# A change to a kernel

A Trainium2 kernel in raw Bass. Each change is traced through the code before it is run; then its result is given, and at the end why.

## The inputs

From the reference program:

~~~python
kernel_name = 'mk_gnn_preln_d4_gnn_r8_d1b04e'
~~~

The reference program's inputs, by name, type and shape:

~~~text
x: float32 [6250, 96]
src: int32 [206250]
dst: int32 [206250]
edge_attr_32: float32 [206250, 32]
edge_attr_96: float32 [206250, 96]
L0_gnn_W1: float32 [96, 192]
L0_gnn_b1: float32 [192]
L0_gnn_W2: float32 [192, 96]
L0_gnn_b2: float32 [96]
L0_gnn_eps: float32 [1]
L1_gnn_We: float32 [32, 96]
L1_gnn_be: float32 [96]
L1_gnn_W1: float32 [96, 96]
L1_gnn_b1: float32 [96]
L1_gnn_W2: float32 [96, 96]
L1_gnn_b2: float32 [96]
L1_gnn_gamma: float32 [96]
L1_gnn_beta: float32 [96]
L2_gnn_W_in: float32 [96, 96]
L2_gnn_b_in: float32 [96]
L2_gnn_gcn_W: float32 [3, 96, 96]
L2_gnn_gcn_b: float32 [3, 96]
L2_gnn_W_out: float32 [96, 96]
L2_gnn_b_out: float32 [96]
L3_gnn_W: float32 [3, 96, 96]
L3_gnn_att_src: float32 [3, 4, 24]
L3_gnn_att_dst: float32 [3, 4, 24]
L3_gnn_bias: float32 [3, 96]
~~~

## The kernel

This version passes the check below. Parts that the changes do not touch are left out, as marked.

~~~python
import concourse.bass as bass
from concourse import mybir
from contextlib import ExitStack
def gnn_kernel(nc, x, src, dst, edge_attr_32, edge_attr_96, L0_W1, L0_b1, L0_W2, L0_b2, L0_eps,
# ... lines 5 to 11 stand in the diff
    ds = bass.ds
    P = 128
    N, D = x.shape
    E = src.shape[0]
    DE = edge_attr_32.shape[1]
    LAYERS, HEADS, C = L3_att_src.shape
    WT = D + HEADS
    NB = -(-N // P)
    Q = 4
    NG = -(-NB // Q)
    NBP = NG * Q
    FULL = N // P
    REST = N - FULL * P
    U = 8
    BT = P // HEADS
    TILES = -(-(-(-E // P) + NB) // BT) * BT
    STEPS = -(-TILES // P) * P
# ... lines 29 to 33 left out
    BG = BT // U
# ... lines 35 to 37 left out
    PARTS = 3
    EP = max(d for d in range(1, P + 1) if E % d == 0)
    EF = E // EP
    ET = -(-E // P)
    REM = E - (ET - 1) * P
    KC = -(-STEPS // P)
    WIDE = Q * P
# ... lines 45 to 56 stand in the diff
            return ctx.enter_context(nc.sbuf_tensor("sb_" + name, shape, dt))
        def sem(name):
            return ctx.enter_context(nc.semaphore(name))
        def dram(name, shape, dt):
# ... lines 61 to 67 stand in the diff
        H = sb("H", [P, NBP, D])
        ACC = sb("ACC", [P, NBP, WT])
        CUT = sb("CUT", [P, BATCHES, P + 1], bf16)
# ... lines 71 to 77 left out
        HOT = sb("HOT", [P, 8, U, P])
        G = sb("G", [P, 8, U, WT])
        EA = sb("EA", [P, 2, U * D])
        NOW = sb("NOW", [P, 2, BT], i32)
        SB = sb("SB", [P, P])
        LW = sb("LW", [P, 4, P + HEADS])
# ... lines 84 to 87 left out
        iota_row = sb("iota_row", [P, P])
        iota_col = sb("iota_col", [P, 1])
        ident = sb("ident", [P, P])
        ones = sb("ones", [P, P])
        WTS = sb("WTS", [D, 14, D])
# ... lines 93 to 97 left out
        dinv = sb("dinv", [P, NBP])
# ... lines 99 to 107 left out
        ACC_flat = ACC[:, :, :].rearrange("p b d -> p (b d)")
        G_flat = G[:, :, :, :].rearrange("p s k d -> p (s k d)")
        HOT_flat = HOT[:, :, :, :].rearrange("p s k n -> p (s k n)")
        EA_flat = EA[:, :, :].rearrange("p a b -> p (a b)")
        ST = EA_flat[:, 0:U * P // 2].bitcast(bf16).rearrange("p (k e) -> p k e", k=U)
        DL = EA_flat[:, U * P // 2:U * P // 2 + 2 * PARTS * P].rearrange("p (b a) -> p b a", b=2)
        spare = 2 * STEPS
# ... lines 115 to 130 stand in the diff
        ind = dabs = ACC_flat[:, 0:STEPS]
        first = ACC_flat[:, STEPS:2 * STEPS]
        keep = ACC_flat[:, 2 * STEPS:3 * STEPS]
        block_of = G_flat[:, STEPS:2 * STEPS]
        begins, ends, chained = (H_flat[:, n * STEPS:(n + 1) * STEPS] for n in range(3))
        starts = HOT_flat[:, 0:STEPS]
# ... lines 137 to 148 left out
        ACCF = ACC[:, :, 0:D]
# ... lines 150 to 152 left out
        sums = [ctx.enter_context(nc.psum_tensor(f"sums{j}", [P, 2, 512], f32)) for j in range(2)]
        psA, psB, psC, psD = (ctx.enter_context(nc.psum_tensor(f"ps{c}", [P, 512], f32)) for c in "ABCD")
        def row(n):
# ... lines 156 to 158 left out
        W_L0A, W_L0B, W_L0C, W_L0D, W_L11, W_L12, W_IN, W_GCN, W_OUT = 0, 1, 2, 3, 4, 5, 6, 7, 10
        W_GAT = 11
        TURNED = [W_IN, W_GCN, W_GCN + 1, W_GCN + 2, W_OUT]
# ... lines 162 to 167 stand in the diff
        rows_in, windows_in = sem("rows_in"), sem("windows_in")
        chain = sem("chain")
        var_ready, root_ready = sem("var_ready"), sem("root_ready")
        table_ready, table_stored = sem("table_ready"), sem("table_stored")
        feature_sums, feature_totals = sem("feature_sums"), sem("feature_totals")
        heads_in = sem("heads_in")
        idx_seen = sem("idx_seen")
        cuts_product, cuts_copied = sem("cuts_product"), sem("cuts_copied")
        CUTS = [(q, c) for q in range(P // BT) for c in range(0, KC, 4)]
        result_ready, out_done = sem("result_ready"), sem("out_done")
        NAMES = ["idx_ready", "attr_in0", "attr_in1", "hot_built", "rows_ready",
# ... lines 179 to 200 stand in the diff
        MOVES = {
            "sum_attr": segment | tiles,
            "sum_relu": gather | segment | attrs | {"ea_flipped": GROUPS, "ea_lifted": GROUPS,
                                                    "ea_product": 2 * GROUPS, "summed": 2 * GROUPS},
            "spread": spread,
            "attend": segment | {"idx_ready": BATCHES, "rows_ready": GROUPS, "lane_step": LANE_STEPS * BATCHES,
                                 "lane_ask": LANE_ASKS * BATCHES, "lane_reply": LANE_ASKS * BATCHES,
                                 "exponent": 2 * BATCHES, "exp_made": 2 * BATCHES}
                      | {n: GROUPS for n in ("hot_read", "st_ready", "d_product", "d_copied")},
# ... lines 210 to 222 stand in the diff
        STORED = [16] + [16 + 16 * NG * (n + 1) for n in range(LAYERS)]
        AHEAD = 3
        assert (NG - AHEAD) % 2 == 0
        def in_pairs(engine, body):
            with engine.Fori(0, NG // 2) as pair:
                body(2 * pair, 0)
                body(2 * pair + 1, 1)
            body(NG - 1, 0)
        GATHERED = {name: [sem(f"gathered{slot}_{name}") for slot in range(UN if kind != "attend" else 8)]
                    for name, kind in PLAN if "idx_ready" in MOVES[kind]}
        class Stage:
            def __init__(self, name):
                n = [a for a, _ in PLAN].index(name)
                self.base = {s: START.get(s, 0) + sum(MOVES[k].get(s, 0) for _, k in PLAN[:n]) for s in NAMES}
                self.gathered = GATHERED.get(name)
                self.end = {s: self.base[s] + MOVES[PLAN[n][1]].get(s, 0) for s in NAMES}
        def freed(t, slots):
            return t.base["seg_done"] - slots
        def firsts(k, n, engine):
            return nc.values_load_multi_w_load_instructions(
                EB[32:33, ds(k, n)], engines=(engine,), min_val=0, max_val=E - P,
                skip_runtime_bounds_check_because="the plan clips them")[1]
        def blocks(k, n, engine):
            return nc.values_load_multi_w_load_instructions(
# ... lines 247 to 253 stand in the diff
        @block.sync
        def _(sp):
            for to, of in ((src_rows, src), (dst_rows, dst)):
                sp.dma_start(to[0:ET - 1, :], of[0:(ET - 1) * P].rearrange("(r e) -> r e", e=P)).then_inc(rows_in, 16)
            sp.dma_start(src_rows[ET - 1:ET, :], src[E - P:E].unsqueeze(0)).then_inc(rows_in, 16)
            sp.dma_start(dst_rows[ET - 1:ET, P - REM:P], dst[E - REM:E].unsqueeze(0)).then_inc(rows_in, 16)
# ... lines 260 to 263 left out
            sp.dma_start(src_k[0:EP, 0:EF].bitcast(i32), src.rearrange("(p f) -> p f", p=EP)).then_inc(src_in, 16)
            sp.dma_start(X[:, 0:FULL, :], x[0:FULL * P, :].rearrange("(b p) d -> p b d", p=P)).then_inc(x_in, 16)
            sp.wait_ge(consts_done, 2)
            sp.dma_start(X[0:REST, FULL, :], x[FULL * P:N, :]).then_inc(x_in, 16)
# ... lines 268 to 294 left out
            def store_groups(t, to, of):
                by_block = to.rearrange("(b p) d -> p b d", p=P)
                with sp.Fori(0, NG) as g:
                    sp.wait_ge(SEM["taken"], g + (t.base["taken"] + 1))
                    sp.dma_start(by_block[:, ds(Q * g, Q), :], of[:, ds(Q * g, Q), :]).then_inc(table_stored, 16)
            def load_attrs(t, attr, width, freed):
                at, name = t.base[freed], SEM[freed]
                for half in range(2):
                    e = firsts(half * U, U, SP)
                    for n in range(U):
                        sp.dma_start(EA[:, half, n * width:(n + 1) * width],
                                     attr[ds(e[n], P), :]).then_inc(SEM[f"attr_in{half}"], 16)
                with sp.Fori(1, ITERS) as it:
                    e = firsts(2 * U * it, 2 * U, SP)
                    for half in range(2):
                        sp.wait_ge(name, 2 * it + (at + half - 1))
                        for n in range(U):
                            sp.dma_start(EA[:, half, n * width:(n + 1) * width],
                                         attr[ds(e[half * U + n], P), :]).then_inc(SEM[f"attr_in{half}"], 16)
            def load_tiles(t, attr):
                with sp.Fori(0, ROUNDS) as it:
                    for half in range(2):
                        e = firsts(UN * U * it + 2 * U * half, 2 * U, SP)
                        for j in range(2 * half, 2 * half + 2):
                            sp.wait_ge(SEM["seg_done"], UN * it + (freed(t, UN) + j + 1))
                            for n in range(U):
# ... lines 321 to 335 stand in the diff
            sp.wait_ge(SEM["seg_done"], Stage("L0").end["seg_done"])
            for n in range(4):
                sp.wait_ge(scattered[n], 16 * len(range(n, EF, 4)))
            load_strips(Stage("L0sum"))
            tables[0] += 1
            store_table(table, ACCF)
            sp.wait_ge(table_stored, STORED[0])
            load_attrs(Stage("L1"), edge_attr_32, DE, "ea_flipped")
            for l in range(LAYERS):
                sp.wait_ge(SEM["taken"], Stage(f"gcn{l}").base["taken"] + 1)
# ... lines 346 to 349 left out
            sp.dma_start(out[0:FULL * P, :].rearrange("(b p) d -> p b d", p=P), X[:, 0:FULL, :]).then_inc(out_done, 16)
            sp.dma_start(out[FULL * P:N, :], X[0:REST, FULL, :]).then_inc(out_done, 16)
            sp.wait_ge(out_done, 32)
        @block.gpsimd
        def _(pool):
# ... lines 355 to 373 left out
            def sums_of(t):
                with pool.Fori(0, ROUNDS) as it:
                    for pair in range(UN // 2):
                        pool.wait_ge(SEM["idx_ready"], UN // 2 * it + (t.base["idx_ready"] + pair + 1))
                        pool.sem_inc(idx_seen, 1)
                        for n in range(2 * U):
                            slot = 2 * pair + n // U
# ... lines 381 to 420 left out
        def _(act):
            act.wait_ge(zeros_ready, 1)
            for g in range(NG):
                width = WIDE if g < NG - 1 else 2 * P
                act.dma_start(counts[g, :, 0:NB, 0:width],
                              zeros[:, 0:width].unsqueeze(1).broadcast_to([P, NB, width])).then_inc(zeroed, 16)
            roots = [0]
            def root(to, of):
                roots[0] += 1
                act.wait_ge(var_ready, roots[0])
                nc.scalar.activation(to, of, ACT.Sqrt).then_inc(root_ready, 1)
            def lift(t):
                def copy(g, half):
                    act.wait_ge(SEM["flipped"], g + (t.base["flipped"] + 1))
                    act.wait_ge(SEM["made"], g + (t.base["made"] - 1))
                    nc.scalar.activation(zT[0:D, half, :], psA[0:D, :], ACT.Copy).then_inc(SEM["lifted"], 1)
                in_pairs(act, copy)
            def lift_mlp(t, halves, bias):
                def copy(g, half):
                    act.wait_ge(SEM["flipped"], g + (t.base["flipped"] + 1))
                    nc.scalar.activation(zT[0:D, half, :], psA[0:D, :], ACT.Copy).then_inc(SEM["lifted"], 1)
                    for q in range(halves):
                        act.wait_ge(SEM["hid_product"], halves * g + (t.base["hid_product"] + q + 1))
# ... lines 444 to 459 stand in the diff
                nc.scalar.activation(to, (psA, psB, psC, psD)[n % 4][:, 0:to.shape[1] * P].rearrange("p (b e) -> p b e", e=P),
                                     ACT.Copy, scale=-BIG).then_inc(cuts_copied, 1)
# ... lines 462 to 468 stand in the diff
            def lift_attrs(half, at):
                act.wait_ge(SEM["ea_flipped"], at)
                half %= 2
                nc.scalar.activation(EA[:, half, U * DE:U * DE + 2 * P], psA[:, 0:2 * P], ACT.Copy)\
# ... lines 473 to 484 left out
            relu(UN - 1, t.end["summed"])
            lift_mlp(Stage("L1mlp"), 1, 2)
            root(HOT[:, 0, 1, 0:D], HOT[:, 0, 1, 0:D])
            for name in ["in"] + [f"gcn{l}" for l in range(LAYERS)] + ["out"]:
# ... lines 489 to 496 stand in the diff
                t = Stage(f"attend{l}")
                def logits(slot, it, n):
                    act.wait_ge(SEM["hot_read"], 8 * it + (t.base["hot_read"] + n + 1))
                    act.wait_ge(SEM["d_product"], 8 * it + (t.base["d_product"] + n))
                    nc.scalar.activation(ST[:, 0:4, :], psA[:, :].rearrange("p (a b) -> p a b", a=4), ACT.Copy)
                    nc.scalar.activation(ST[:, 4:8, :], psB[:, :].rearrange("p (a b) -> p a b", a=4), ACT.Copy)\
# ... lines 503 to 505 left out
                    nc.scalar.activation(DL[:, slot // BG, slot % BG * part:(slot % BG + 1) * part],
                                         psC[:, 0:part], ACT.Copy).then_inc(SEM["d_copied"], 1)
# ... lines 508 to 526 left out
        def _(pe):
# ... lines 528 to 543 left out
            for c in range(4):
                part = ind[0:NB, c * quarter:(c + 1) * quarter]
                nc.tensor.matmul(sums[c // 2][:, c % 2, 0:quarter], edge_dv[:, :], part, start=True, stop=True)
                last = nc.tensor.matmul((psA, psB, psC, psD)[c][:, 0:quarter], ones[0:NB, :], part, start=True, stop=True)
# ... lines 548 to 572 left out
            def flip_blocks(t, g, half):
                pe.wait_ge(SEM["staged"], g + (t.base["staged"] + 1))
                pe.wait_ge(SEM["lifted"], g + t.base["lifted"])
                for q in range(Q):
                    last = nc.tensor.transpose(psA[0:D, q * P:(q + 1) * P], zb[:, half, q * D:(q + 1) * D], ident[:, :])
                last.then_inc(SEM["flipped"], 1)
            def dense_stage(t, w):
                def product(g, half):
                    pe.wait_ge(SEM["lifted"], g + (t.base["lifted"] + 1))
                    pe.wait_ge(SEM["taken"], g + (t.base["taken"] - 1))
                    for q in range(Q):
                        last = nc.tensor.matmul((psD, psC)[half][:, q * D:(q + 1) * D],
# ... lines 585 to 592 left out
            def mlp_stage(t, halves, w1, w2):
# ... lines 594 to 599 left out
                def product(g):
                    pe.wait_ge(SEM["hid_ready"], halves * g + (t.base["hid_ready"] + halves))
                    pe.wait_ge(SEM["taken"], g + t.base["taken"])
                    for q in range(Q):
                        for h in range(halves):
                            last = nc.tensor.matmul(psD[:, q * D:(q + 1) * D], hid[0:D, h, q * P:(q + 1) * P],
                                                    WTS[:, w2 + h, :], start=(h == 0), stop=(h == halves - 1))
                    last.then_inc(SEM["made"], 1)
# ... lines 608 to 615 left out
            def segment_group(t, it, unroll, n, hot, slot, width):
                bank = sums[n % 2]
                pe.wait_ge(SEM["acc_step"], unroll * U * it + (t.base["acc_step"] + U * (n - 1)))
                for k in range(U):
                    last = nc.tensor.matmul(bank[:, k // 4, k % 4 * width:(k % 4 + 1) * width],
                                            HOT[:, hot, k, :], G[:, slot, k, 0:width], start=True, stop=True)
                last.then_inc(SEM["seg_done"], 1)
            def tile_sums(t, width):
                with pe.Fori(0, ROUNDS) as it:
                    for j in range(UN):
# ... lines 626 to 672 stand in the diff
                half %= 2
                pe.wait_ge(SEM[f"attr_in{half}"], attr_at)
                pe.wait_ge(SEM["ea_lifted"], t.base["ea_lifted"] + g0)
                for q in range(2):
                    last = nc.tensor.transpose(psA[:, q * P:(q + 1) * P], EA[:, half, q * P:(q + 1) * P], ident[:, :])
                last.then_inc(SEM["ea_flipped"], 1)
# ... lines 679 to 700 left out
            for n in range(2):
                pe.wait_ge(feature_sums, 1 + n)
                nc.tensor.matmul(psB[:, n * D:(n + 1) * D], ones[:, :], HOT[:, 0, n, 0:D],
                                 start=True, stop=True).then_inc(feature_totals, 1)
            dense_stage(Stage("in"), W_IN)
# ... lines 706 to 712 stand in the diff
                t2 = Stage(f"attend{l}")
                def flip_hot(slot, it, n):
                    pe.wait_ge(SEM["hot_built"], 8 * it + (t2.base["hot_built"] + n + 1))
                    pe.wait_ge(SEM["st_ready"], 8 * it + (t2.base["st_ready"] + n))
                    for k in range(U):
                        last = nc.tensor.transpose((psA, psB)[k // 4][:, k % 4 * P:(k % 4 + 1) * P],
                                                   HOT[:, slot, k, :], ident[:, :])
                    last.then_inc(SEM["hot_read"], 1)
                def logits(it, n):
# ... lines 722 to 725 left out
                    for k in range(U):
                        last = nc.tensor.matmul(psC[:, k * part:(k + 1) * part], ST[:, k, :],
                                                DDP[:, ds(b[k], 1), :, :].rearrange("p b s h -> p (b s h)"),
                                                start=True, stop=True)
                    last.then_inc(SEM["d_product"], 1)
                def reply(it, half, n):
                    pe.wait_ge(SEM["lane_ask"], 2 * LANE_ASKS * it + (t2.base["lane_ask"] + LANE_ASKS * half + n + 1))
                    if n == 0:
                        last = nc.tensor.transpose(psD[:, 0:P], SB[:, :], ident[:, :])
                    elif n == 1:
                        last = nc.tensor.matmul(psD[:, P:2 * P + HEADS], ones[:, :], LW[:, 2, :], start=True, stop=True)
                    elif n == 2:
                        last = nc.tensor.matmul(psD[:, P:2 * P], ones[:, :], LW[:, 2, 0:P], start=True, stop=True)
                    elif n == 3:
                        last = nc.tensor.transpose(psD[:, 2 * P:3 * P], LW[:, 0, 0:P], ident[:, :])
                    else:
                        last = nc.tensor.matmul(psD[:, 3 * P:3 * P + HEADS], HOT[0:1, BG * half, 0, :],
# ... lines 743 to 787 left out
        def _(dve):
            done = [0]
            v = nc.vector
            def link(ins):
                done[0] += 1
                ins.then_inc(chain, 1)
                dve.wait_ge(chain, done[0])
# ... lines 795 to 900 left out
            def sort_step(of, to, size, gap):
# ... lines 902 to 905 left out
                if full:
                    ins, outs = grouped(of, 0, full), grouped(to, 0, full)
# ... lines 908 to 913 left out
                rest = SORTED - full
# ... lines 915 to 928 left out
                for n, (a, b, small, large) in enumerate(halves):
                    v.tensor_tensor(small, a, b, ALU.min)
                    last = v.tensor_tensor(large, a, b, ALU.max)
                    if n == len(halves) - 1:
                        link(last)
            turn = 0
            for size in (2 << n for n in range((SORTED - 1).bit_length())):
                sort_step(keys[turn], keys[1 - turn], size, 0)
                turn = 1 - turn
                gap = size // 4
                while gap:
                    sort_step(keys[turn], keys[1 - turn], 2 * gap, gap)
                    turn = 1 - turn
                    gap //= 2
# ... lines 943 to 949 stand in the diff
            v.tensor_scalar(slot_of, place_, 4, 4, left, right).then_inc(slots_ready, 1)
            dve.wait_ge(slots_ready, 1)
            dve.wait_ge(windows_in, 2 * KC * 16)
# ... lines 953 to 985 left out
            counts = [a[:, 0:TILES].rearrange("p (b t) -> p b t", t=BT) for a in (begins, ends)]
# ... lines 987 to 1027 left out
            def add_up(t, it, unroll, n, width):
                b = blocks(unroll * U * it + U * n, U, DVE)
                dve.wait_ge(SEM["seg_done"], unroll * it + (t.base["seg_done"] + n + 1))
                for k in range(U):
                    to = ACC[:, ds(b[k], 1), 0:width].squeeze(1)
# ... lines 1033 to 1035 left out
            def sum_stage(t, width, prepare, gathers=True):
# ... lines 1037 to 1044 left out
                def turn(it, slots):
                    for j in slots:
                        if j < UN - 1:
                            ready(it, j + 1)
                        else:
                            ready(it + 1, 0)
                        add_up(t, it, UN, j, width)
                        if gathers and j % 2 and len(slots) == UN:
                            sources(it + 1, j // 2)
# ... lines 1054 to 1060 left out
            def take(t, use, banks=(psD, psC), prepare=None):
                def use_group(g, half):
                    dve.wait_ge(SEM["made"], g + (t.base["made"] + 1))
                    use(g, banks[half][:, 0:Q * D].rearrange("p (b d) -> p b d", b=Q)).then_inc(SEM["taken"], 1)
                def prepare_group(g):
                    ins = prepare(g)
                    ins.then_inc(SEM["prepared"], 1)
                if not prepare:
                    v.memset(plan[:, 7:8], 0.0).then_inc(SEM["prepared"], NG)
                    in_pairs(dve, use_group)
                else:
                    for g in range(AHEAD):
                        prepare_group(g)
                    with dve.Fori(0, (NG - AHEAD) // 2) as pair:
                        for half in range(2):
                            prepare_group(2 * pair + half + AHEAD)
                            use_group(2 * pair + half, half)
# ... lines 1078 to 1101 stand in the diff
                    for n in range(2):
                        use(2 * pair + (1 + n), 1 - n, 2 * pair + n)
                        front(2 * pair + (3 + n), 1 - n, 2 * pair + (2 + n))
                for n in range(NG - 2, NG):
                    use(n, n % 2, n - 1)
                dve.wait_ge(SEM["sums_taken"], t.end["sums_taken"])
            t0 = Stage("L0")
            sum_stage(t0, D + 1, None, gathers=False)
            root(v.tensor_scalar(dinv[:, :], ACC[:, :, D], 1.0, None, ALU.add))
            link(v.reciprocal(dinv[:, :], dinv[:, :]))
# ... lines 1112 to 1119 stand in the diff
            link(v.tensor_tensor(ACCF, H[:, :, :], over_blocks(row(R_BE)), ALU.add))
            v.memset(plan[:, 7:8], 0.0).then_inc(table_ready, 1)
            dve.wait_ge(table_stored, STORED[0])
            link(v.tensor_copy(ACCF, H[:, :, :]))
# ... lines 1124 to 1137 left out
            v.tensor_reduce(hot0, by_feature, AX.X, ALU.add).then_inc(feature_sums, 1)
# ... lines 1139 to 1143 left out
            v.tensor_reduce(hot1, ACC[:, 0:NB, 0:D].rearrange("p b d -> p d b"), AX.X, ALU.add).then_inc(feature_sums, 1)
# ... lines 1145 to 1151 left out
            link(v.tensor_tensor(H[:, :, :], H[:, :, :], over_blocks(row(R_BETA)), ALU.add))
            link(v.scalar_tensor_tensor(X[:, :, :], H[:, :, :], 0.0, X[:, :, :], ALU.max, ALU.add))
            normalise()
            take(Stage("in"), lambda g, p: v.tensor_tensor(
                H[:, ds(Q * g, Q), :], p, row(R_BIN).broadcast_to([P, Q, D]), ALU.add))
# ... lines 1157 to 1163 stand in the diff
                        ins.then_inc(SEM["hop_step"], 1)
                        dve.wait_ge(SEM["hop_step"], 2 * g + (t.base["hop_step"] + n))
                    hop_step(v.tensor_tensor(agg, agg, dinv[:, part].unsqueeze(2).broadcast_to([P, Q, D]), ALU.mult), 1)
                    hop_step(v.tensor_tensor(agg, agg, row(R_GCNB + l - 1).broadcast_to([P, Q, D]), ALU.add), 2)
                    return v.scalar_tensor_tensor(into, agg, 0.0, into, ALU.max, ALU.add)
# ... lines 1169 to 1178 stand in the diff
                 prepare=prepare_hop(LAYERS, t))
            normalise()
            for l in range(LAYERS):
                score = Stage(f"gat{l}")
                def attend_to(g, p):
                    part = ds(Q * g, Q)
                    by_head = [H[:, part, :], HOT_flat[:, 0:Q * D].rearrange("p (b d) -> p b d", b=Q)]
                    dve.wait_ge(SEM["taken"], g + score.base["taken"])
                    v.tensor_copy(ACC[:, part, 0:D], p)
                    for n, r in enumerate((R_ASRC, R_ADST)):
                        last = v.tensor_tensor(by_head[n], p, row(r + l).broadcast_to([P, Q, D]), ALU.mult)
                    last.then_inc(SEM["scored"], 1)
                    dve.wait_ge(SEM["scored"], g + (score.base["scored"] + 1))
                    for n, to in enumerate((ACC[:, part, D:WT], DD[:, part, :])):
                        last = v.tensor_reduce(to, by_head[n].rearrange("p b (h c) -> p b h c", h=HEADS), AX.X, ALU.add)
# ... lines 1194 to 1395 left out
~~~

## The check

Each version is built for the chip and then run in the instruction-level simulator with its race detector on. The run must end, and the outputs must be finite and agree with the reference within bounds. A version can fail by a data race, a semaphore race, a deadlock, NaN or inf, wrong values, a read of memory that it has not written, or a refusal by the build. The simulator fills memory that was never written with NaN and refuses most reads of bytes that still belong to an earlier tile.

## Change 1, to the kernel above

~~~diff
--- before.py
+++ after.py
@@ -5,7 +5,7 @@
                L1_We, L1_be, L1_W1, L1_b1, L1_W2, L1_b2, L1_gamma, L1_beta,
                L2_W_in, L2_b_in, L2_gcn_W, L2_gcn_b, L2_W_out, L2_b_out,
                L3_W, L3_att_src, L3_att_dst, L3_bias, out):
-    f32, i32, bf16 = mybir.dt.float32, mybir.dt.int32, mybir.dt.bfloat16
+    f32, i32, bf16, f16 = mybir.dt.float32, mybir.dt.int32, mybir.dt.bfloat16, mybir.dt.float16
     ALU, ACT, AX = mybir.AluOpType, mybir.ActivationFunctionType, mybir.AxisListType
     DVE, PE, SP, ACTE = (mybir.EngineType.DVE, mybir.EngineType.PE, mybir.EngineType.SP,
                          mybir.EngineType.Activation)
@@ -45,12 +45,14 @@
     SRCS = 64
     LOCAL = SRCS * WIDE
     PADS = NG
-    RING = 14
+    RING = 10
+    ROWS_OF_STRIP = 2
+    STRIPS = -(-NB // ROWS_OF_STRIP)
     SORTED = -(-EF // P) * P
-    PAIR_STEPS = (2 * NB)
+    PAIR_STEPS = 2 * STRIPS
     assert BATCHES % 2 == 0 and GROUPS % UN == 0 and UN == BG == 4 and STEPS <= 4 * 512 and 0 < REM < P
     assert NG % 2 == 1 and NBP - NB == Q - 1 and PAIR_STEPS % RING == 0 and NB < SRCS - SORTED // WIDE and NB * P + EP <= NG * WIDE
-    assert SORTED < LOCAL and (PADS + 1) * P * LOCAL < 1 << 26 and RING * WIDE <= 7 * U * P
+    assert SORTED < LOCAL and (PADS + 1) * P * LOCAL < 1 << 26 and SORTED <= 1 << 11
     ctx = ExitStack()
     with ctx:
         def sb(name, shape, dt=f32):
@@ -61,7 +63,7 @@
             return nc.dram_tensor(name, shape, dt, kind="Internal").ap()
         table = dram("feature_table", [NBP * P, D], f32)
         gat_table = dram("attention_table", [NBP * P, WT], f32)
-        counts = dram("edge_counts", [PADS + 1, P, SRCS, WIDE], f32)
+        counts = dram("edge_counts", [PADS + 1, P, SRCS, WIDE], f16)
         src_rows = dram("src_rows", [ET, P], i32)
         dst_rows = dram("dst_rows", [ET, P], i32)
         X = sb("X", [P, NBP, D])
@@ -115,16 +117,20 @@
         zb, zT, hid = (a.rearrange("p (q a) -> p q a", q=2) for a in (
             HOT_flat[:, 7 * U * P:8 * U * P], EA_flat[:, 0:1024], G_flat[:, 8 * U * WT - 1024:8 * U * WT]))
         assert 4 * STEPS + P // BT * P <= 8 * U * P
-        AGG = G_flat[:, 0:NBP * D].rearrange("p (b d) -> p b d", d=D)
-        ring = HOT_flat[:, 0:RING * WIDE].rearrange("p (r n) -> p r n", r=RING)
-        lifted_sums = zT
-        LW_flat = LW[:, :, :].rearrange("p a b -> p (a b)")
-        zeros = LW_flat[:, 0:WIDE]
-        fronts = [LW_flat[:, 0:WIDE], EA_flat[:, 1024:1024 + WIDE]]
+        ring = G_flat[:, 0:RING * ROWS_OF_STRIP * WIDE // 2].bitcast(f16)\
+                     .rearrange("p (r s n) -> p r s n", r=RING, s=ROWS_OF_STRIP)
+        row_parts = HOT_flat[:, 0:NB * PARTS * D // 2].bitcast(bf16).rearrange("p (s t d) -> p s t d", s=NB, t=PARTS)
+        assert RING * ROWS_OF_STRIP * WIDE // 2 <= 8 * U * WT - 1024 and NB * PARTS * D // 2 <= 7 * U * P
+        parted = EA_flat[:, 0:Q * D].rearrange("p (b d) -> p b d", d=D)
+        fronts = [EA_flat[:, Q * D + n * WIDE // 2:Q * D + (n + 1) * WIDE // 2].bitcast(bf16)
+                  .rearrange("p (q n) -> p q n", q=Q) for n in range(2)]
+        front_parts = LW[:, :, :].rearrange("p a b -> p (a b)")[:, 0:PARTS * D // 2].bitcast(bf16)\
+                                 .rearrange("p (t d) -> p t d", t=PARTS)
         front_sums = SB[:, 0:D]
+        zeros = LW[:, :, :].rearrange("p a b -> p (a b)")[:, 0:WIDE // 2].bitcast(f16)
         keys = [G_flat[:, spare:spare + SORTED], HOT_flat[:, 3 * STEPS:3 * STEPS + SORTED]]
         src_k, place, alone, low = (a[:, 0:SORTED] for a in (H_flat, H_flat[:, 2 * STEPS:], ACC_flat, ACC_flat[:, STEPS:]))
-        slot_of, tally, mark = keys[0].bitcast(i32), keys[1], ACC_flat[:, 0:SORTED]
+        slot_of, tally, mark = keys[0].bitcast(i32), keys[1][:, 0:SORTED // 2].bitcast(f16), ACC_flat[:, 0:SORTED]
         assert SORTED <= STEPS and spare + SORTED <= 8 * U * WT
         win_i = [H_flat[:, n * STEPS:(n + 1) * STEPS].bitcast(i32) for n in range(2)]
         win_f = [H_flat[:, 2 * STEPS:3 * STEPS], G_flat[:, 0:STEPS]]
@@ -162,6 +168,7 @@
         x_in, dst_in, const_in, weights_in = sem("x_in"), sem("dst_in"), sem("const_in"), sem("weights_in")
         src_in, places_in, zeros_ready, zeroed = sem("src_in"), sem("places_in"), sem("zeros_ready"), sem("zeroed")
         slots_ready, scattered = sem("slots_ready"), [sem(f"scattered{n}") for n in range(4)]
+        parts_ready = sem("parts_ready")
         iota_done, consts_done = sem("iota_done"), sem("consts_done")
         setup_operand, setup_product = sem("setup_operand"), sem("setup_product")
         plan_ready = sem("plan_ready")
@@ -179,22 +186,23 @@
                  "seg_done", "acc_step", "ea_flipped", "ea_lifted", "ea_product", "summed",
                  "hot_read", "st_ready", "d_product", "d_copied",
                  "lane_step", "lane_ask", "lane_reply", "exponent", "exp_made",
-                 "strip_read", "sums_lifted", "sums_turned", "sums_taken", "front_built", "virtual_turned", "virtual_ready",
-                 "prepared", "staged", "flipped", "lifted", "hid_product", "hid_ready", "made", "taken", "scored", "hop_step"]
+                 "strip_read", "sums_made", "sums_added", "sums_taken", "front_built", "virtual_made", "virtual_ready",
+                 "prepared", "staged", "flipped", "lifted", "hid_product", "hid_ready", "made", "taken", "scored", "hop_step", "part_step"]
         NAMES += [f"strip_in{n}" for n in range(RING)] + [f"tile_in{n}" for n in range(UN)]
         SEM = {n: sem(n) for n in NAMES}
         START = {"seg_done": 8, "acc_step": 2 * U, "flipped": 2, "made": 2, "strip_read": RING} | {n: 2 for n in (
-            "sums_turned", "sums_taken")} | {n: 1 for n in (
+            "sums_made", "sums_taken")} | {n: 1 for n in (
             "lifted", "taken", "hid_ready", "ea_lifted", "summed", "st_ready", "d_product",
             "d_copied")}
         LANE_STEPS, LANE_ASKS = 22, 5
         HEAD_STEPS, HEAD_ASKS = 11, 4
         gather = {"idx_ready": GROUPS // 2}
         segment = {"hot_built": GROUPS, "seg_done": GROUPS, "acc_step": TILES}
+        PARTED = PARTS + 1
         tiles = {f"tile_in{n}": ROUNDS * U * 16 for n in range(UN)}
-        FIRST_STRIPS = [len(range(s, NB, RING)) for s in range(RING)]
-        spread = {n: NG for n in ("sums_lifted", "sums_turned", "sums_taken", "front_built")}
-        spread |= {"virtual_turned": 1, "virtual_ready": 1, "strip_read": NG * NB}
+        FIRST_STRIPS = [len(range(s, STRIPS, RING)) for s in range(RING)]
+        spread = {n: NG for n in ("sums_made", "sums_added", "sums_taken", "front_built")}
+        spread |= {"virtual_made": 1, "virtual_ready": 1, "strip_read": NG * STRIPS}
         spread |= {f"strip_in{s}": 16 * (FIRST_STRIPS[s] + NG // 2 * PAIR_STEPS // RING) for s in range(RING)}
         attrs = {"attr_in0": ITERS * U * 16, "attr_in1": ITERS * U * 16, "rows_ready": GROUPS}
         dense = {n: NG for n in ("prepared", "staged", "flipped", "lifted", "made", "taken")}
@@ -210,13 +218,15 @@
             "dense": dense,
             "scores": dense | {"scored": NG},
             "hop": dense | {"hop_step": 2 * NG},
+            "split": dense | {"part_step": PARTED * NG},
+            "hop_split": dense | {"hop_step": 2 * NG, "part_step": PARTED * NG},
             "mlp1": dense | {"hid_product": NG, "hid_ready": NG},
             "mlp2": dense | {"hid_product": 2 * NG, "hid_ready": 2 * NG},
         }
         PLAN = [("L0", "sum_attr"), ("L0sum", "spread"), ("L0mlp", "mlp2"), ("L1", "sum_relu"),
                 ("L1mlp", "mlp1"), ("in", "dense")]
         for l in range(LAYERS):
-            PLAN += [(f"gcn{l}", "hop" if l else "dense"), (f"gcnsum{l}", "spread")]
+            PLAN += [(f"gcn{l}", "hop_split" if l else "split"), (f"gcnsum{l}", "spread")]
         PLAN += [("out", "hop")]
         for l in range(LAYERS):
             PLAN += [(f"gat{l}", "scores"), (f"attend{l}", "attend")]
@@ -247,7 +257,7 @@
                 EB[64:65, ds(k, n)], engines=(engine,), min_val=0, max_val=NB - 1,
                 skip_runtime_bounds_check_because="the plan clips them")[1]
         def strip_count(t, pair, q):
-            slot = (NB + q) % RING
+            slot = (STRIPS + q) % RING
             nth = FIRST_STRIPS[slot] + q // RING
             return 16 * PAIR_STEPS // RING * pair + (t.base[f"strip_in{slot}"] + 16 * nth + 16)
         block = ctx.enter_context(nc.Block())
@@ -321,15 +331,19 @@
                                 sp.dma_start(G[:, j, n, 0:D], attr[ds(e[j % 2 * U + n], P), :])\
                                   .then_inc(SEM[f"tile_in{j}"], 16)
             def load_strips(t):
-                for s in range(NB):
-                    sp.wait_ge(SEM["strip_read"], t.base["strip_read"] + s + 1 - RING)
-                    sp.dma_start(ring[:, s % RING, 0:2 * P], counts[NG - 1, :, s, 0:2 * P])\
-                      .then_inc(SEM[f"strip_in{s % RING}"], 16)
+                for k in range(STRIPS):
+                    n = min(ROWS_OF_STRIP, NB - ROWS_OF_STRIP * k)
+                    sp.wait_ge(SEM["strip_read"], t.base["strip_read"] + k + 1 - RING)
+                    sp.dma_start(ring[:, k % RING, 0:n, 0:2 * P],
+                                 counts[NG - 1, :, ROWS_OF_STRIP * k:ROWS_OF_STRIP * k + n, 0:2 * P])\
+                      .then_inc(SEM[f"strip_in{k % RING}"], 16)
                 with sp.Fori(0, NG // 2) as pair:
                     for q in range(PAIR_STEPS):
-                        slot = (NB + q) % RING
-                        sp.wait_ge(SEM["strip_read"], PAIR_STEPS * pair + (t.base["strip_read"] + NB + q + 1 - RING))
-                        sp.dma_start(ring[:, slot, :], counts[ds(2 * pair + q // NB, 1), :, q % NB, :].squeeze(0))\
+                        slot, k = (STRIPS + q) % RING, q % STRIPS
+                        n = min(ROWS_OF_STRIP, NB - ROWS_OF_STRIP * k)
+                        sp.wait_ge(SEM["strip_read"], PAIR_STEPS * pair + (t.base["strip_read"] + STRIPS + q + 1 - RING))
+                        sp.dma_start(ring[:, slot, 0:n, :], counts[ds(2 * pair + q // STRIPS, 1), :,
+                                                                   ROWS_OF_STRIP * k:ROWS_OF_STRIP * k + n, :].squeeze(0))\
                           .then_inc(SEM[f"strip_in{slot}"], 16)
             sp.wait_ge(table_ready, 1)
             load_tiles(Stage("L0"), edge_attr_96)
@@ -444,16 +458,6 @@
                         nc.scalar.activation(hid[0:D, q, :], (psB, psC)[q][0:D, :], ACT.Relu,
                                              bias=BCOL[:, bias + q:bias + q + 1]).then_inc(SEM["hid_ready"], 1)
                 in_pairs(act, copy)
-            def lift_sums(t):
-                def copy(n, half, width=WIDE):
-                    act.wait_ge(SEM["strip_read"], NB * n + (t.base["strip_read"] + NB))
-                    act.wait_ge(SEM["sums_turned"], n + (t.base["sums_turned"] - 1))
-                    nc.scalar.activation(lifted_sums[0:D, half, 0:width], (psA, psB)[half][0:D, 0:width], ACT.Copy)\
-                      .then_inc(SEM["sums_lifted"], 1)
-                copy(0, 0, 2 * P)
-                with act.Fori(0, NG // 2) as pair:
-                    copy(2 * pair + 1, 1)
-                    copy(2 * pair + 2, 0)
             for n, (q, c) in enumerate(CUTS):
                 act.wait_ge(cuts_product, n + 1)
                 to = CUT[:, 4 * c + q:min(4 * (c + 4), BATCHES):4, 0:P]
@@ -462,7 +466,6 @@
             root(stat[:, 1, :], stat[:, 0, :])
             root(dinv[:, :], dinv[:, :])
             act.wait_ge(const_in, 14 * 16)
-            lift_sums(Stage("L0sum"))
             lift_mlp(Stage("L0mlp"), 2, 0)
             root(stat[:, 1, :], stat[:, 0, :])
             t = Stage("L1")
@@ -489,8 +492,6 @@
                 if name == "in":
                     root(stat[:, 1, :], stat[:, 0, :])
                 lift(Stage(name))
-                if name.startswith("gcn"):
-                    lift_sums(Stage("gcnsum" + name[3:]))
             root(stat[:, 1, :], stat[:, 0, :])
             for l in range(LAYERS):
                 lift(Stage(f"gat{l}"))
@@ -626,47 +627,48 @@
                         pe.wait_ge(SEM["hot_built"], UN * it + (t.base["hot_built"] + j + 1))
                         pe.wait_ge(SEM[f"tile_in{j}"], 16 * U * it + (t.base[f"tile_in{j}"] + 16 * U))
                         segment_group(t, it, UN, j, j % 2, j, width)
-            def spread_stage(t, rows):
-                def strip(bank, s, slot, width=WIDE):
-                    nc.tensor.matmul(bank[0:D, 0:width], rows[:, s, 0:D], ring[:, slot, 0:width],
-                                     start=(s == 0), stop=(s == NB - 1)).then_inc(SEM["strip_read"], 1)
-                def turn(n, half, blocks_of=Q):
-                    pe.wait_ge(SEM["sums_lifted"], n + (t.base["sums_lifted"] + 1))
+            banks_of = [(sums[0][:, 0], sums[0][:, 1], sums[1][:, 0], sums[1][:, 1]), (psA, psB, psC, psD)]
+            def spread_stage(t):
+                def strip(n, k, slot, banks, front):
+                    for r in range(min(ROWS_OF_STRIP, NB - ROWS_OF_STRIP * k)):
+                        s = ROWS_OF_STRIP * k + r
+                        for q, bank in enumerate(banks):
+                            last = nc.tensor.matmul(bank[:, 0:PARTS * D], ring[:, slot, r, q * P:(q + 1) * P],
+                                                    row_parts[:, s, :, :].rearrange("p t d -> p (t d)"),
+                                                    start=(s == 0), stop=(s == NB - 1 and not front[q]))
+                    last.then_inc(SEM["strip_read"], 1)
+                def add_fronts(n, half, banks):
                     pe.wait_ge(SEM["front_built"], n + (t.base["front_built"] + 1))
-                    pe.wait_ge(SEM["sums_taken"], n + (t.base["sums_taken"] - 1))
-                    for q in range(blocks_of):
-                        to = (psC, psD)[half][:, q * D:(q + 1) * D]
-                        nc.tensor.matmul(to, lifted_sums[0:D, half, q * P:(q + 1) * P], ident[0:D, 0:D],
-                                         start=True, stop=False)
-                        last = nc.tensor.matmul(to, fronts[half][:, q * P:(q + 1) * P], front_sums,
-                                                start=False, stop=True)
-                    last.then_inc(SEM["sums_turned"], 1)
+                    for q, bank in enumerate(banks):
+                        last = nc.tensor.matmul(bank[:, 0:PARTS * D], fronts[half][:, q, :],
+                                                front_parts.rearrange("p t d -> p (t d)"), start=False, stop=True)
+                    last.then_inc(SEM["sums_made"], 1)
                 def pair_of_sums(pair, first):
                     for q in range(PAIR_STEPS):
-                        half, s, slot = 1 - q // NB, q % NB, (NB + q) % RING
-                        n = 2 * pair + (1 + q // NB)
-                        if s == 0:
-                            pe.wait_ge(SEM["sums_lifted"], n + (t.base["sums_lifted"] - 1))
+                        half, k, slot = 1 - q // STRIPS, q % STRIPS, (STRIPS + q) % RING
+                        n = 2 * pair + (1 + q // STRIPS)
+                        if k == 0:
+                            pe.wait_ge(SEM["sums_taken"], n + (t.base["sums_taken"] - 1))
                         pe.wait_ge(SEM[f"strip_in{slot}"], strip_count(t, pair, q))
-                        strip((psA, psB)[half], s, slot)
-                        if first and q == U:
-                            pe.wait_ge(SEM["sums_lifted"], t.base["sums_lifted"] + 1)
-                            nc.tensor.transpose(psD[:, 0:D], lifted_sums[0:D, 0, P:2 * P], ident[0:D, 0:D])\
-                              .then_inc(SEM["virtual_turned"], 1)
-                        if first and q == 2 * U:
+                        strip(n, k, slot, banks_of[1 - half], [True] * Q)
+                        if first and q == STRIPS // 2:
                             pe.wait_ge(SEM["virtual_ready"], t.base["virtual_ready"] + 1)
-                            turn(0, 0, 1)
-                        elif s == 2 * U:
-                            turn(n - 1, 1 - half)
-                for s in range(NB):
-                    pe.wait_ge(SEM[f"strip_in{s % RING}"], t.base[f"strip_in{s % RING}"] + 16 * (s // RING + 1))
-                    strip(psA, s, s % RING, 2 * P)
+                            add_fronts(0, 0, banks_of[1][0:1])
+                        if k == STRIPS - 1:
+                            add_fronts(n, half, banks_of[1 - half])
+                for k in range(STRIPS):
+                    pe.wait_ge(SEM[f"strip_in{k % RING}"], t.base[f"strip_in{k % RING}"] + 16 * (k // RING + 1))
+                    strip(0, k, k % RING, banks_of[1][0:2], [True, False])
+                pe.wait_ge(SEM["strip_read"], t.base["strip_read"] + STRIPS)
+                pe.sem_inc(SEM["virtual_made"], 1)
                 pair_of_sums(0, True)
                 with pe.Fori(1, NG // 2) as pair:
                     pair_of_sums(pair, False)
-                turn(NG - 1, 0)
             tile_sums(Stage("L0"), D + 1)
-            spread_stage(Stage("L0sum"), H)
+            pe.wait_ge(SEM["acc_step"], Stage("L0").end["acc_step"])
+            pe.wait_ge(parts_ready, 1)
+            spread_stage(Stage("L0sum"))
+            pe.wait_ge(SEM["sums_taken"], Stage("L0sum").end["sums_taken"])
             mlp_stage(Stage("L0mlp"), 2, W_L0A, W_L0C)
             t = Stage("L1")
             def attr_product(half, attr_at, g1, g0):
@@ -706,7 +708,8 @@
             for l in range(LAYERS):
                 dense_stage(Stage(f"gcn{l}"), W_GCN + l)
                 pe.wait_ge(SEM["taken"], Stage(f"gcn{l}").end["taken"])
-                spread_stage(Stage(f"gcnsum{l}"), ACC)
+                spread_stage(Stage(f"gcnsum{l}"))
+                pe.wait_ge(SEM["sums_taken"], Stage(f"gcnsum{l}").end["sums_taken"])
             dense_stage(Stage("out"), W_OUT)
             for l in range(LAYERS):
                 dense_stage(Stage(f"gat{l}"), W_GAT + l)
@@ -943,7 +946,8 @@
             assert turn == 0
             link(v.memset(mark[:, 0:1], 0.0))
             link(v.tensor_tensor(mark[:, 1:SORTED], keys[0][:, 1:SORTED], keys[0][:, 0:SORTED - 1], ALU.is_equal))
-            link(v.tensor_tensor_scan(tally, mark, ones[:, 0:1].broadcast_to([P, SORTED]), 0.0, ALU.mult, ALU.add))
+            link(v.tensor_tensor_scan(low, mark, ones[:, 0:1].broadcast_to([P, SORTED]), 0.0, ALU.mult, ALU.add))
+            link(v.tensor_copy(tally, low))
             link(v.memset(low_[:, SORTED - 1:SORTED], 1))
             link(v.tensor_scalar(low_[:, 0:SORTED - 1], mark[:, 1:SORTED], 0.0, None, ALU.is_equal))
             link(v.copy_predicated(place, low_, keys[0]))
@@ -1078,24 +1082,32 @@
                     for g in range(NG - AHEAD, NG):
                         use_group(g, g % 2)
                 dve.wait_ge(SEM["taken"], t.end["taken"])
-            def take_sums(t, to, besides):
+            banks_of = [(sums[0][:, 0], sums[0][:, 1], sums[1][:, 0], sums[1][:, 1]), (psA, psB, psC, psD)]
+            def whole(bank):
+                return bank[:, 0:PARTS * D].rearrange("p (t d) -> p d t", t=PARTS)
+            def take_sums(t):
                 def front(n, half, g):
-                    dve.wait_ge(SEM["sums_turned"], n + (t.base["sums_turned"] - 1))
-                    v.tensor_tensor(fronts[half].rearrange("p (q n) -> p q n", q=Q),
-                                    iota_row[:, :].unsqueeze(1).broadcast_to([P, Q, P]),
+                    dve.wait_ge(SEM["sums_made"], n + (t.base["sums_made"] - 1))
+                    v.tensor_tensor(fronts[half], iota_row[:, :].unsqueeze(1).broadcast_to([P, Q, P]),
                                     fronts_of[:, ds(Q * g, Q)].unsqueeze(2).broadcast_to([P, Q, P]), ALU.is_equal)\
                      .then_inc(SEM["front_built"], 1)
                 def use(n, half, g, blocks_of=Q):
-                    dve.wait_ge(SEM["sums_turned"], n + (t.base["sums_turned"] + 1))
-                    part = ds(Q * g, blocks_of)
-                    v.tensor_tensor(to[:, part, :], (psC, psD)[half][:, 0:blocks_of * D].rearrange("p (b d) -> p b d", d=D),
-                                    besides[:, part, :], ALU.add).then_inc(SEM["sums_taken"], 1)
-                if to is not besides:
-                    link(v.tensor_copy(to[:, NB:NBP, :], besides[:, NB:NBP, :]))
+                    dve.wait_ge(SEM["sums_made"], n + (t.base["sums_made"] + 1))
+                    dve.wait_ge(SEM["sums_taken"], n + t.base["sums_taken"])
+                    for q in range(blocks_of):
+                        last = v.tensor_reduce(parted[:, q, :], whole(banks_of[1 - half][q]), AX.X, ALU.add)
+                    last.then_inc(SEM["sums_added"], 1)
+                    dve.wait_ge(SEM["sums_added"], n + (t.base["sums_added"] + 1))
+                    to = ACC[:, ds(Q * g, blocks_of), 0:D]
+                    v.tensor_tensor(to, to, parted[:, 0:blocks_of, :], ALU.add).then_inc(SEM["sums_taken"], 1)
                 front(0, 0, NG - 1)
                 front(1, 1, 0)
-                dve.wait_ge(SEM["virtual_turned"], t.base["virtual_turned"] + 1)
-                v.tensor_copy(front_sums, psD[:, 0:D]).then_inc(SEM["virtual_ready"], 1)
+                dve.wait_ge(SEM["virtual_made"], t.base["virtual_made"] + 1)
+                link(v.tensor_reduce(front_sums, whole(psB), AX.X, ALU.add))
+                for n in range(PARTS - 1):
+                    link(v.tensor_copy(front_parts[:, n, :], front_sums))
+                    link(v.tensor_tensor(front_sums, front_sums, front_parts[:, n, :], ALU.subtract))
+                v.tensor_copy(front_parts[:, PARTS - 1, :], front_sums).then_inc(SEM["virtual_ready"], 1)
                 use(0, 0, NG - 1, 1)
                 front(2, 0, 1)
                 with dve.Fori(0, NG // 2 - 1) as pair:
@@ -1112,8 +1124,15 @@
             link(v.tensor_scalar(epsp[:, :], epsp[:, :], 1.0, None, ALU.add))
             link(v.scalar_tensor_tensor(X[:, :, :], H[:, :, :], epsp[:, 0:1], X[:, :, :], ALU.mult, ALU.add))
             link(v.tensor_tensor(X[:, :, :], X[:, :, :], over_blocks(row(R_L0B2)), ALU.add))
+            for n in range(4):
+                dve.wait_ge(scattered[n], 16 * len(range(n, EF, 4)))
+            rows = H[:, 0:NB, :]
+            for n in range(PARTS - 1):
+                link(v.tensor_copy(row_parts[:, :, n, :], rows))
+                link(v.tensor_tensor(rows, rows, row_parts[:, :, n, :], ALU.subtract))
+            v.tensor_copy(row_parts[:, :, PARTS - 1, :], rows).then_inc(parts_ready, 1)
             dve.wait_ge(zeroed, 16 * NG)
-            take_sums(Stage("L0sum"), ACCF, ACCF)
+            take_sums(Stage("L0sum"))
             take(Stage("L0mlp"), lambda g, p: v.tensor_tensor(X[:, ds(Q * g, Q), :], p, X[:, ds(Q * g, Q), :], ALU.add),
                  banks=(psD, psD))
             normalise()
@@ -1157,7 +1176,7 @@
             def prepare_hop(l, t):
                 def prepare(g):
                     part = ds(Q * g, Q)
-                    into, agg = H[:, part, :], AGG[:, part, :]
+                    into, agg = H[:, part, :], ACC[:, part, 0:D]
                     if l == 0:
                         return v.tensor_scalar(into, into, 0.0, None, ALU.max)
                     def hop_step(ins, n):
@@ -1169,10 +1188,21 @@
                 return prepare
             for l in range(LAYERS):
                 t = Stage(f"gcn{l}")
-                take(t, lambda g, p: v.tensor_tensor(
-                    ACC[:, ds(Q * g, Q), 0:D], p, dinv[:, ds(Q * g, Q)].unsqueeze(2).broadcast_to([P, Q, D]), ALU.mult),
-                    prepare=prepare_hop(l, t))
-                take_sums(Stage(f"gcnsum{l}"), AGG, ACCF)
+                def part_step(ins, g, n):
+                    ins.then_inc(SEM["part_step"], 1)
+                    dve.wait_ge(SEM["part_step"], PARTED * g + (t.base["part_step"] + n))
+                def split(g, p):
+                    blocks_of = NB - Q * g if isinstance(g, int) and g == NG - 1 else Q
+                    part, rest = ds(Q * g, blocks_of), parted[:, 0:blocks_of, :]
+                    row = ACC[:, part, 0:D]
+                    part_step(v.tensor_tensor(ACC[:, ds(Q * g, Q), 0:D], p,
+                                              dinv[:, ds(Q * g, Q)].unsqueeze(2).broadcast_to([P, Q, D]), ALU.mult), g, 1)
+                    part_step(v.tensor_copy(row_parts[:, part, 0, :], row), g, 2)
+                    part_step(v.tensor_tensor(rest, row, row_parts[:, part, 0, :], ALU.subtract), g, 3)
+                    part_step(v.tensor_copy(row_parts[:, part, 1, :], rest), g, 4)
+                    return v.tensor_tensor(row_parts[:, part, 2, :], rest, row_parts[:, part, 1, :], ALU.subtract)
+                take(t, split, prepare=prepare_hop(l, t))
+                take_sums(Stage(f"gcnsum{l}"))
             link(v.tensor_tensor(X[:, :, :], X[:, :, :], over_blocks(row(R_BOUT)), ALU.add))
             t = Stage("out")
             take(t, lambda g, p: v.tensor_tensor(X[:, ds(Q * g, Q), :], p, X[:, ds(Q * g, Q), :], ALU.add),
~~~

### Trace

1. Diff, in order.
- f16 is added.
- RING goes 14 to 10. Two rows make one strip: STRIPS = ceil(NB/2), PAIR_STEPS = 2*STRIPS.
- `counts` becomes f16.
- `ring` moves from HOT to G. AGG is dropped. `row_parts` (bf16) goes in HOT, `parted` and `fronts` in EA, `front_parts` in LW, and `tally` and `zeros` become f16.
- `parts_ready` and `part_step` are new. `sums_lifted`/`sums_turned` become `sums_made`/`sums_added`.
- Plan kinds "split" and "hop_split" are added.
- SP loads strips of two rows. ACT loses `lift_sums`.
- PE writes sums in `[P, PARTS*D]` form over eight banks, and waits for the end of `sums_taken`.
- DVE gets a three-part reduction, a split of H for L0, and a `split` consumer in each gcn stage.

2. Sizes. `G[:, j, n, 0:D]` takes rows of `edge_attr_96`, so D = 96. `BG == 4` with U = 8 gives BT = 32, HEADS = 4, WT = 100. NB is a multiple of 7 (old `2*NB % 14 == 0`), is 1 mod 4, below 64, with NG odd: NB = 49, NG = 13, NBP = 52. STRIPS = 25 and PAIR_STEPS = 50, divisible by 10. Ring: 10*2*512/2 = 5120 <= 6400-1024 = 5376. Parts: 49*3*96/2 = 7056 <= 7168. An output is 288 fp32 columns, inside one 512-column bank. All asserts hold.

3. Are the strips counted right? FIRST_STRIPS for 25 strips over 10 slots is 3 for slots 0 to 4 and 2 for 5 to 9. At pair 0, q = 0, the slot is 25 % 10 = 5, nth = 2, and the wait is base+48, the third load of slot 5. At q = 49 the slot is 4, nth = 3+4 = 7, and the wait is base+128, the eighth load. Each pair adds 5 loads per slot. Strip 24 has one row (n = 1) in both SP and PE. `strip_read` rises once per strip, 13*25 in total. The counts agree.

4. Is bank reuse in the sums ordered? Group 0 uses psA and psB. n = 1 uses `sums` and waits `sums_taken >= base+0`, already met by START 2. n = 2 reuses psA to psD and waits base+1, set by `use(0)`. n = 3 waits base+2, after `use(1)`. The last, n = 12, waits base+11, after `use(10)`. `use` adds into ACC only after its own `sums_added` wait, so the reductions are complete before the bank is released. Accumulation starts once per bank, at s = 0, with a single group in each, so its written bits are not cleared midway. Ordered.

5. Virtual block: PE waits `strip_read >= base+25`, then raises `virtual_made`. DVE reduces psB while PE writes the `sums` banks or psA, which are different banks. `front_parts` is complete before `virtual_ready`, and `add_fronts(0)` waits for that. `front(2)` waits `sums_made >= base+1`, the first real `add_fronts`, before it rewrites `fronts[0]`. No conflict here.

6. Producers for L0sum: `row_parts` over HOT is written after `add_up` waited for all of L0's segment matmuls, and the scatter semaphores are waited first because `tally` sits in HOT. PE waits for `parts_ready`. SP fills the ring in G after `seg_done` reaches its end. Counts up to 2048 are exact in f16, as `SORTED <= 1 << 11` asserts. This closes.

7. EA layout now. `zT` is still `EA_flat[:, 0:1024]` with q=2: half 0 is columns 0:512, half 1 is 512:1024, partitions 0:96 used. `parted = EA_flat[:, 0:Q * D]` is columns 0:384 on 128 partitions. `fronts` occupy 384:640 and 640:896. So `parted` lies wholly inside zT half 0. In a sum stage zT is idle, because lift of a dense stage needs PE flips and PE waits for `sums_taken` end first. Question: is `parted` touched only in sum stages?

8. It is not. `split`, the consumer in each gcn `take`, does `part_step(v.tensor_tensor(rest, row, row_parts[:, part, 0, :], ALU.subtract), g, 3)` with `rest = parted[:, 0:blocks_of, :]`, then reads `rest` twice. During that same stage ACT runs `lift(Stage(name))`, which writes `zT[0:D, half, :]` from psA. For even g that is EA columns 0:512.

9. Which waits stand between them? `lift.copy(g)` waits `flipped >= g+base+1` and `made >= g+base-1`. With START made = 2, lift(2) needs only product(0) made. `split(0)` starts at `made >= base+1`, the very same event. Lift(2) also needs flip(2). `flip_blocks(2)` waits for `staged` of group 2 and `lifted >= base+2`, meaning lifts 0 and 1. Prepared groups 0, 1 and 2 are issued before `use_group(0)`, so DVE's take does not gate staging input. None of these waits names `taken` or `part_step`.

10. Could the omitted PE loop order flip(2) behind a `taken` wait? The strictest plausible placement is after product(1). It waits `taken >= 1+base-1 = base`, met by START 1. In a middle trip, product(3) waits `taken >= base+2`, so uses 0 and 1 are done; flip(4) and lift(4) can follow while `split(2)` or `split(3)` still writes and reads `parted`. Staging is in omitted lines, but `staged` feeds from `prepared`, and preparation runs three groups ahead of use. No printed line orders lift(4) against split(3).

11. The opposite direction is also open. Lift(2) puts group 2's operand in zT half 0, and product(2) needs only `taken >= base+1`, that is split(0). Split(1), started by made(1), subtracts into columns 0:384 on all partitions while product(2) may still need them. ACT and DVE are separate engines, ordered only by semaphores, as the Trainium skill's architecture overview states. The old consumer wrote ACC only and did not touch EA, so this overlap is new.

12. Other new operands: f16 against bf16 in the matmul are both 2-byte, and `tensor_reduce` reads one PSUM input. The Trainium skill does not say that mixed 2-byte operands are refused. PSUM writes stay fp32. `row_parts` in gcn stays under HOT column 7056, clear of zb at 7168, and `hid` in G lies above column 5376, clear of the ring.

13. Forecast: the sum stages look sound, but in gcn0 the `parted` scratch shares EA columns 0:384 with zT half 0 while ACT lifts and DVE splits run side by side. The race detector should report this unordered pair before wrong values are compared. A refusal over mixed matmul types is the lesser risk.

Verdict before the run: it fails with a data race (chance of passing: 6 in 100).

### Result

The version failed with a data race.

~~~text
RaceCondition: Single-core race (core 0)
WRITE(sb_EA) without proper synchronization with prior op WRITE(sb_EA) which is Activation instruction #531, but this WRITE is only synchronized with Activation instructions through #529.
Prior Instruction I-9044 : ACT Activation wait:S[made]>=R[Activation_tmp_9041] out=[dt.float32@sb_EA_set:[[1536, 96], [1, 512]]] in=[dt.float32@psA_set:[[512, 96], [1, 512]], 0, 1, 0] func=ActivationFunctionType.Copy  update:S[lifted]++1
Current Instruction I-22745 : DVE TensorTensor wait:S[part_step]>=R[DVE_tmp_22742] out=[dt.float32@sb_EA_set:[[1536, 128], [1, 384]]] in=[dt.float32@sb_ACC_set:R[DVE_tmp_22730][[5200, 128], [100, 4], [1, 96]], dt.bfloat16@sb_HOT_set:R[DVE_tmp_22740][[16384, 128], [288, 4], [1, 96]]] op=AluOpType.subtract  update:S[part_step]++1
~~~

## Trying a fix

Steps 8 to 10 found it: `I-9044` is the lift into `zT` half 0 (512 columns), `I-22745` the `split` subtract into `parted` (384), synchronized only through #529, not #531. One repair is disjoint bytes; EA columns 1024:1408 avoid `zT` and `fronts` without delaying lifts.

~~~diff
--- before.py
+++ after.py
@@ -122,5 +122,5 @@
         row_parts = HOT_flat[:, 0:NB * PARTS * D // 2].bitcast(bf16).rearrange("p (s t d) -> p s t d", s=NB, t=PARTS)
         assert RING * ROWS_OF_STRIP * WIDE // 2 <= 8 * U * WT - 1024 and NB * PARTS * D // 2 <= 7 * U * P
-        parted = EA_flat[:, 0:Q * D].rearrange("p (b d) -> p b d", d=D)
+        parted = EA_flat[:, 1024:1024 + Q * D].rearrange("p (b d) -> p b d", d=D)
         fronts = [EA_flat[:, Q * D + n * WIDE // 2:Q * D + (n + 1) * WIDE // 2].bitcast(bf16)
                   .rearrange("p (q n) -> p q n", q=Q) for n in range(2)]
~~~

`parted` ends at column 1408 of 1536, above `zT`, and the old second front used this region beside `zT`. `fronts` still overlap `zT`, but in the gcn layers are written after the end of `taken` and read before PE's next flips. L1 and attend reuse these columns in separate stages. A left-out alias of EA, or a later race or wrong value in the gcn stages that this fault hid, is the remaining risk. Chance of passing: 83 in 100.

The patched version passed the check.

The run confirms that moving `parted` alone is enough for the check; the patched version was not run on a chip. The patch cures the fault by separation, adds no wait and gives up no overlap of lifts with `split`, nor any part of the change. `fronts` still shares columns 384 to 895 with `zT`, but is used only in sum stages, so the printed code shows no other place to mend; views of EA in left-out lines cannot be judged by reading here, and for them the argument rests on the run.

## Why change 1 failed

The deciding rule is that overlapping accesses by two engines, at least one of them a write, need synchronization. The Trainium skill's architecture overview says that engines run in parallel and that unsynchronized access to the same memory is a real hazard. Before the change no printed DVE write to EA ran inside the dense part of a gcn layer (`gcn{l}`); the second front, in EA, was written after the end of `taken`. A chip is exposed too: the remainder or the lifted operand can be overwritten before use (not run).

The trace in hindsight. The forecast was right. Steps 7 to 9 decided it.

Step 5 has a false clause, "while PE writes the `sums` banks or psA": `add_fronts(0, 0, banks_of[1][0:1])`, the first write to psA after group 0's strips, follows the `virtual_ready` wait, so it comes after DVE's reduction of psB. The conclusion there stands.

Step 10 guessed the order of PE's omitted loop ("strictest plausible placement"); the message confirms the missing ordering, not that placement. Step 11's overlap of split(1) with product(2) has the same cause and is absent from the patched version. Step 12's doubt over float16 against bfloat16 is settled for build and simulator by the pass, not for the chip.

To carry over. When a scratch buffer made for one stage gains a user in another, list every view of its bytes and every engine live in that second stage. Then check that the waits cover the look-ahead, here the lifts of later groups.
